# A change to a kernel

A Trainium2 kernel in raw Bass. Each change is traced through the code before it is run; then its result is given, and at the end why.

## The inputs

From the reference program:

~~~python
kernel_name = 'mk_recurrent_d1_jaxref_r8_281d79'
~~~

The reference program's inputs, by name, type and shape:

~~~text
L0_attn_x: float32 [16, 256, 128]
L0_attn_Wq: float32 [128, 128]
L0_attn_Aq: float32 [128, 8]
L0_attn_Bq: float32 [8, 128]
L0_attn_Wk: float32 [128, 128]
L0_attn_Ak: float32 [128, 8]
L0_attn_Bk: float32 [8, 128]
L0_attn_Wv: float32 [128, 128]
L0_attn_Av: float32 [128, 8]
L0_attn_Bv: float32 [8, 128]
L0_attn_Wp: float32 [128, 128]
L0_ffn_W1: float32 [8, 128, 512]
L0_ffn_b1: float32 [8, 512]
L0_ffn_W2: float32 [8, 512, 128]
L0_ffn_b2: float32 [8, 128]
L0_ffn_Wr: float32 [128, 8]
L0_ffn_br: float32 [8]
~~~

## The kernel

This version passes the check below. Parts that the changes do not touch are left out, as marked.

~~~python
from contextlib import ExitStack
import numpy as np
import concourse.bass as bass
import concourse.mybir as mybir
F32 = mybir.dt.float32
BF16 = mybir.dt.bfloat16
I32 = mybir.dt.int32
U32 = mybir.dt.uint32
ALU = mybir.AluOpType
ACT = mybir.ActivationFunctionType
AX = mybir.AxisListType
P = 128
NB, T, D = 16, 256, 128
NT = NB * T // P
H, DH = 16, 8
NP = H // 2
BLK = 64
NBLK = T // BLK
RANK = 8
LORA_SCALE = 16 / RANK
E, HID = 8, 512
# ... lines 22 to 25 left out
SLOT_TILES = (NB * T + E * (P - 1)) // P
# ... lines 27 to 29 left out
LN_GROUPS = (slice(0, 4), slice(4, 16), slice(16, NT))
# ... lines 31 to 41 left out
HALF = 64
# ... lines 43 to 48 left out
UNITS = ([(3, (p, p + 1)) for p in range(0, NP, 2)] + [(2, (p, p + 1)) for p in range(0, NP, 2)]
         + [(1, tuple(range(p, p + 4))) for p in (0, 4)] + [(0, tuple(range(NP)))])
NU = len(UNITS)
GROUPS = ((0, 1), (2, 3), (4, 5), (6, 7), (8, 9), (10,))
NG = len(GROUPS)
BURSTS = ((0, 1, 2, 3), (4, 5, 6, 7), (8, 9, 10))
NPV = len(BURSTS)
BURST_OF = {u: n for n, units in enumerate(BURSTS) for u in units}
# ... lines 57 to 63 stand in the diff
PLACES = [divmod(g, NG) for g in TURNS]
TILES_AT = {place: (t,) for t, place in enumerate(PLACES)}
SCATTER_TURNS = [n for n in range(ROWS_TURN + 3, TURNS[-1] + 1) if n % NG in (0, 2, 3, 5)] + [TURNS[-1]]
QUADS = (SLOT_TILES + 3) // 4
ROWS_PLACE = divmod(ROWS_TURN, NG)
TURN_AT = {PLACES[4 * q - 2]: q for q in range(2, QUADS)} | {ROWS_PLACE: 0, divmod(TURNS[4] - 1, NG): 1}
FETCH_AT = {divmod(ROWS_TURN - 4 + t, NG): (t,) for t in range(12)}
FETCH_AT |= {divmod(TURNS[4 * (t // 4) - 2] - (7, 6, 4, 3)[t % 4], NG): (t,) for t in range(12, SLOT_TILES)}
EXPERT_AT = {(0, g): g for g in range(NG)} | {(1, 1): 6, (1, 2): 7}
# ... lines 73 to 78 left out
LOGITS_AT = {divmod(g + 1, NG): ms for (_, g), ms in XT_AT.items()}
CHOOSE_AT, COUNT_AT, RANK_AT, SLOTS_AT = (1, 0), (1, 1), (1, 2), (1, 3)
TILE_HOT_AT = (1, 4)
ROW_HOT_AT = {(1, 5): 0, (2, 0): 1, (2, 1): 2, (2, 2): 3}
IDS_AT, TILE_EXPERTS_AT = (2, 3), (2, 4)
PROJECT_FIRST = {6: 2, 8: 3}
TURN_FIRST = {(0, 4): 2, (0, 7): 3, (0, 9): 4}
LOGITS_FIRST = {(0, 3): 0, (0, 5): 1, (0, 7): 2, (0, 9): 3, (1, 0): 4}
MOMENTS_FIRST = {(0, 3): (16,), (0, 4): (17,), (0, 5): (18,), (0, 6): (19, 20), (0, 7): (21,), (0, 8): (22, 23), (0, 9): (24, 25), (0, 10): (26, 27),
# ... lines 88 to 96 stand in the diff
LOAD_AT = {divmod(FIRST_LOAD + c, NG): c for c in range(CHUNKS)}
GATE_AT = {divmod(FIRST_LOAD + n, NG): c for c, n in enumerate((4, 5, 6, 8, 9, 10, 11, 12))}
PRODUCT_AT = {divmod(i * NG + g + 1, NG): c for (i, g), c in GATE_AT.items()}
GATED_AT = {divmod(FIRST_LOAD + n, NG): c for c, n in enumerate((6, 7, 8, 10, 12, 13, 14))}
STORE_AT = {divmod(i * NG + g + 1, NG): c for (i, g), c in GATED_AT.items()}
def bank_uses():
    vec, act = [], []
    for b in range(2):
        act.append(("xT", b))
        vec.append(("qk", b))
    act.append(("v", 0))
    for b in range(2):
        for u in range(NU):
            vec.append(("max", b, u))
            if b == 0 and u in PROJECT_FIRST:
                vec.append(("qk", PROJECT_FIRST[u]))
            if (b, u) in TURN_FIRST:
                act.append(("xT", TURN_FIRST[b, u]))
            if (b, u) in LOGITS_FIRST:
# ... lines 116 to 121 stand in the diff
                act.append(("scores", i, u))
                if i + 2 < NB:
                    vec.append(("max", i + 2, u))
            act += [("xT", m) for m in XT_AT.get((i, g), ())]
            vec += [("logits", m) for m in LOGITS_AT.get((i, g), ())]
            if i > 0 and g == TURN_O:
                vec.append(("o_tok", i - 1))
            if i + AHEAD < NB and g == PROJECT:
                vec.append(("qk", i + AHEAD))
            if i + 1 < NB and g == TURN_MAX:
# ... lines 132 to 139 stand in the diff
                act.append(("counts",))
            if (i, g) == RANK_AT:
                vec.append(("rank",))
            if (i, g) == IDS_AT:
                vec.append(("ids",))
            if (i, g) == CROW_AT:
                vec.append(("crow",))
            if (i, g) == CROW_SPREAD_AT:
                vec += [("crow", 0), ("crow", 1)]
            if (i, g) in TURN_AT:
                act.append(("rows", TURN_AT[i, g]))
            for t in TILES_AT.get((i, g), ()):
                if t < SLOT_TILES:
                    vec.append(("hidden", t))
                if t > 0:
                    vec.append(("y", t - 1))
    vec.append(("o_tok", NB - 1))
# ... lines 157 to 159 left out
def program(nc, x, w_dense, lora, br, b1, w_experts, const_f32, const_bf16, const_rows, zero_rows, out):
    x_tiles = x.rearrange("b (j p) d -> p (b j) d", p=P)
# ... lines 162 to 168 left out
    with ctx:
        def sb(name, shape, dt=F32):
            return ctx.enter_context(nc.sbuf_tensor(name, shape, dt))
# ... lines 172 to 180 left out
        of_half = cf[:, 2 * P + 50:2 * P + 52]
# ... lines 182 to 203 left out
        b2_sb = lora_sb[:, 6 * P:7 * P]
        br_sb = sb("br_sb", [P, E])
        b1_sb = sb("b1_sb", [P, E, NC_H])
        b1_flat = sb("b1_cols", [P, E * NC_H * E + 32 - E])
        b1_cols = b1_flat[:, 0:E * NC_H * E].rearrange("p (e c k) -> p e c k", e=E, c=NC_H)
# ... lines 209 to 214 stand in the diff
        stats = sb("stats", [P, NT, 6])
        ln = sb("ln", [P, 8, NT])
        rstd, nmr = sb("rstd", [P, NT]), sb("nmr", [P, NT])
        rem = sb("rem", [P, 2, 2, T])
        parts = sb("parts", [P, PART_BUFS, 3, 2, T], BF16)
# ... lines 220 to 230 left out
        qk_all = sb("qk_stack", [P, STACKS, NP, 2, T], BF16)
        q_all, k_all = qk_all[:, :, :, 0], qk_all[:, :, :, 1]
        q_stack, k_stack = ([a[:, s] for s in range(STACKS)] for a in (q_all, k_all))
        v_diag = [sb(f"v_diag{r}", [P, NBLK, NP, 32]) for r in range(2)]
        v_halves = [v[:, :, :, :].rearrange("p n h (c d) -> p (n h) c d", c=2) for v in v_diag]
        probs = sb("probs", [P, PROBS, 512])
        row_max = [sb(f"row_max{r}", [P, NBLK, NP]) for r in range(2)]
        nmax = [sb(f"nmax{r}", [P, NBLK, MAX_PARTS, NP], BF16) for r in range(2)]
        nmax_rem = sb("nmax_rem", [P, NBLK, NP])
        nmax_rem2 = sb("nmax_rem2", [P, NBLK, NP])
        nmaxT = [sb(f"nmaxT{r}", [2 * MAX_PARTS * NP, T], BF16) for r in range(2)]
# ... lines 242 to 257 left out
        y_slot = sb("y_slot", [P, 3, D])
        y_tok = xn_all
        gate_e = [w_slot[r][:, 0:CHUNK * D].rearrange("p (j d) -> p j d", d=D) for r in range(2)]
        names = """x_in0 x_in1 x_in2 x_in3 x_in4 dense_in ident_in constants_in masks_in later_in br_in b1_in b1_pad b1_spread nmax_r2 zero_src lora_ps w_eff_done experts_in
            var_done std_done nmr_done dve_seq xn_vec xn_pool xn_act lg_done part1_done part2_done part3_done
# ... lines 263 to 269 stand in the diff
        S = {n: sem(n) for n in names}
        vec_full, vec_empty = ([sem(f"vec_{n}{k}") for k in range(4)] for n in ("full", "empty"))
        act_full, act_empty = ([sem(f"act_{n}{k}") for k in range(3)] for n in ("full", "empty"))
        def wait(eng, name, value):
            if value > 0:
                eng.wait_ge(S[name], value)
# ... lines 276 to 289 left out
        def wait_act_emptied(eng, *key):
            k, use = ACTS[key]
            eng.wait_ge(act_empty[k], use + 1)
# ... lines 293 to 300 left out
        def load_const_rows(eng, c, s0, s1):
            for j in range(2):
                eng.dma_start(qk_all[CONST_SLOT + j::ROW_STEP, s0:s1].rearrange("x b p s t -> x b (p s t)"),
                              const_rows[j].unsqueeze(1).to_broadcast([P // ROW_STEP, s1 - s0, 2 * NP * T])).then_inc(S[f"const_rows{c}"], 16)
        block = ctx.enter_context(nc.Block())
        @block.sync
        def _(sp):
            def load_x(c, n0, n1):
                sp.dma_start(x_all[:, n0:n1, :], x_tiles[:, n0:n1, :]).then_inc(S[f"x_in{c}"], 16)
            load_x(0, 0, 4)
            sp.dma_start(cf[:, 0:P], const_f32[:, 0:P]).then_inc(S["ident_in"], 16)
            sp.wait_ge(S["dense_in"], 32)
            load_x(1, 4, 8)
            sp.dma_start(cb[:, 0:FIRST_CB], const_bf16[:, 0:FIRST_CB]).then_inc(S["masks_in"], 16)
            load_x(2, 8, 16)
            sp.dma_start(cf[:, P:], const_f32[:, P:]).then_inc(S["constants_in"], 16)
            def clear_max_rows(b):
                wait_act_emptied(sp, "scores", b - STACKS, NU - 1)
                sp.dma_start(q_all[FIRST_MAX::MAX_STEP, b % STACKS], zero_rows.rearrange("x (p t) -> x p t", p=NP)).then_inc(S[f"max_zeroed{b % 2}"], 16)
            def store_both(b, part):
                sp.wait_ge(S[f"part{part + 1}_done"], b + 1)
                for c in PLACES_BOTH[part]:
                    sp.dma_start(qk_all[c::ROW_STEP, b % STACKS].rearrange("x p s t -> x p (s t)"),
                                 parts[:, b % PART_BUFS, part].rearrange("p s t -> p (s t)")).then_inc(S[f"q{part + 1}_out{b % PART_BUFS}"], 16)
            def load_max_rows(b):
                wait_act_emptied(sp, "nmax", b)
                sp.dma_start(q_all[FIRST_MAX::MAX_STEP, b % STACKS], nmaxT[b % 2][:, :]).then_inc(S[f"max_in{b % 2}"], 16)
            def keep_rows(c):
                if c == 0:
                    sp.wait_ge(S["xn_vec"], len(NORM_VEC))
                    sp.wait_ge(S["xn_act"], len(NORM_ACT))
                sp.wait_ge(S["xn_pool"], len([n for n in NORM_POOL if n < 8 * (c + 1)]))
                sp.dma_start(xn_tiles[:, 8 * c:8 * (c + 1), :], xn_all[:, 8 * c:8 * (c + 1), :]).then_inc(S["rows_kept"], 16)
            for b in range(AHEAD):
                for part in range(3):
                    store_both(b, part)
                    store_q(sp, b, part)
                    if b >= K_ON_ACT:
                        store_k(sp, b, part)
                if b == 0:
                    load_x(3, 16, 24)
                    load_x(4, 24, 32)
                    load_const_rows(sp, 1, 1, 2)
                if b == 1:
                    load_const_rows(sp, 2, 2, STACKS)
                    sp.dma_start(cb[:, FIRST_CB:], const_bf16[:, FIRST_CB:]).then_inc(S["later_in"], 16)
            def load_expert(e):
                sp.dma_start(w_all[:, e, 0:NB1], w_experts[e]).then_inc(S["experts_in"], 16)
            def load_y(c):
                if c == 0:
                    for r in range(3):
                        sp.wait_ge(S[f"y_out{r}"], 16 * (SLOT_TILES // 3))
                tiles = slice(CHUNK * c, CHUNK * (c + 1))
                sp.dma_start(y_tok[:, tiles, :], y_tiles[:, tiles, :]).then_inc(S[f"gathered{c}"], 16)
            def store_out(c):
# ... lines 356 to 361 stand in the diff
                        if i + 3 >= STACKS:
                            clear_max_rows(i + 3)
                        store_both(i + 3, 0)
                        store_q(sp, i + 3, 0)
                        store_k(sp, i + 3, 0)
                    if i > 0 and g == 1 and i + 3 < NB:
                        store_both(i + 3, 1)
                        store_q(sp, i + 3, 1)
                        store_k(sp, i + 3, 1)
                    if g == TURN_MAX + 1:
                        if i + 1 < NB:
                            load_max_rows(i + 1)
                    if i > 0 and g == TURN_MAX + 2 and i + 3 < NB:
                        store_q(sp, i + 3, 2)
                        store_k(sp, i + 3, 2)
                    if (i, g) in EXPERT_AT:
# ... lines 378 to 383 stand in the diff
                        store_out(STORE_AT[i, g])
            for c in range(CHUNKS - 1):
                if c not in STORE_AT.values() or [at for at, n in STORE_AT.items() if n == c][0] >= (NB, 0):
                    store_out(c)
            sp.wait_ge(S["added_vec"], CHUNKS)
            sp.dma_start(out_tiles[:, NT - 4:NT - 2, :], y_tok[:, NT - 4:NT - 2, :]).then_inc(S["stored"], 16)
            sp.wait_ge(S["last_done"], 1)
            sp.dma_start(out_tiles[:, NT - 2:NT, :], y_tok[:, NT - 2:NT, :]).then_inc(S["stored"], 16)
            sp.wait_ge(S["stored"], (CHUNKS + 1) * 16)
        @block.gpsimd
        def _(pool):
# ... lines 395 to 401 left out
            def third_part(b):
                r = b % PART_BUFS
                wait(pool, f"q3_out{r}", 16 * COPIES[2] * (b // PART_BUFS))
                pool.wait_ge(S["part2_done"], b + 1)
                pool.tensor_tensor(parts[:, r, 2], rem[:, b % 2], parts[:, r, 1], ALU.subtract).then_inc(S["part3_done"], 1)
            def normalise(n):
                pool.tensor_scalar(xn_all[:, n, :], x_all[:, n, :], rstd[:, n:n + 1], nmr[:, n:n + 1], ALU.mult, ALU.add).then_inc(S["xn_pool"], 1)
            def fetch_rows(t):
                q = t // 4
                if t == 0:
                    pool.wait_ge(S["rows_done"], 1)
                    pool.wait_ge(S["rows_kept"], 16 * 4)
                if q >= 2:
# ... lines 415 to 420 stand in the diff
                                   ALU.mult).then_inc(S["tile_hot_done"], 1)
            def scatter_y(t):
                wait_vec_emptied(pool, "y", t)
                if t == 0:
                    pool.wait_ge(S["tokens_done"], 1)
                pool.indirect_dma_start(y_dram[:, :], bass.IndirectOffsetOnAxis(token_of[:, t:t + 1], axis=0),
                                        y_slot[:, t % 3, :], None).then_inc(S[f"y_out{t % 3}"], 16)
            def bias_columns():
                pool.wait_ge(S["b1_in"], 16)
                pool.tensor_scalar(w_all[:, :, NB1:CROW], b1_sb[:, :, :], -1.0, None, ALU.mult).then_inc(S["b1_done"], 1)
                pool.tensor_scalar(b1_cols, b1_sb[:, :, :].unsqueeze(3).to_broadcast([P, E, NC_H, E]), 0.0, None, ALU.max).then_inc(S["b1_spread"], 1)
                pool.wait_ge(S["b1_spread"], 1)
                flat = b1_flat[:, 0:E * NC_H * E]
                for c in range(NC_H):
                    pool.tensor_copy(flat[:, c * E::NC_H * E + 1][:, 0:E], b1_sb[:, :, c]).then_inc(S["b1_cols_done"], 1)
            def max_parts(b):
                r = b % 2
                for u in range(NU):
                    wait_vec_emptied(pool, "max", b, u)
                wait_act_full(pool, "nmax", b - 2)
                pool.tensor_scalar(nmax[r][:, :, 0, :], row_max[r][:, :, :], -1.0, None, ALU.mult).then_inc(S["nmax1"], 1)
# ... lines 442 to 444 left out
                pool.tensor_scalar(nmax[r][:, :, 1, :], nmax_rem[:, :, :], -1.0, None, ALU.mult).then_inc(S["nmax2"], 1)
# ... lines 446 to 448 left out
                pool.tensor_scalar(nmax[r][:, :, 2, :], nmax_rem2[:, :, :], -1.0, None, ALU.mult).then_inc(S["nmax3"], 1)
# ... lines 450 to 453 left out
            for r in range(2):
                pool.tensor_copy(v_halves[r][:, :, :, DH], of_half.unsqueeze(1).to_broadcast([P, NBLK * NP, 2])).then_inc(S["vd_one"], 1)
            pool.wait_ge(S["part3_done"], 1)
            pool.wait_ge(S["nmr_done"], 2)
            for n in range(6, 16):
                normalise(n)
# ... lines 460 to 465 stand in the diff
            for n in NORM_POOL:
                if n >= 16:
                    normalise(n)
            for i in range(NB):
                for g, units in enumerate(GROUPS):
# ... lines 471 to 473 left out
                    if g == PROJECT + 2 and i + AHEAD < NB:
                        third_part(i + AHEAD)
                    for t in range(SLOT_TILES):
                        if SCATTER_TURNS[t] == i * NG + g:
                            if g in (0, 3):
                                wait_act_full(pool, "scores", i, units[1])
                            elif TILES_AT[i, g][0] < SLOT_TILES:
                                wait_vec_full(pool, "hidden", TILES_AT[i, g][0])
                            scatter_y(t)
                    if g == 0 and 0 < i < NB - 1:
# ... lines 484 to 489 stand in the diff
            act.dma_start(dense[:, :], w_dense).then_inc(S["dense_in"], 16)
            act.wait_ge(S["zero_src"], 1)
            act.activation(ln[:, 7, 0:1], zeros[:, 0:1], ACT.Sqrt)
            def deviation(group):
                g = LN_GROUPS[group]
                act.wait_ge(S["var_done"], group + 1)
                act.activation(ln[:, 4, g], ln[:, 3, g], ACT.Sqrt, bias=eps[:, :], scale=1.0 / D).then_inc(S["std_done"], 1)
            def normalise(n):
                act.wait_ge(S["nmr_done"], 1 if n < 4 else 2)
                act.activation(xn_all[:, n, :], x_all[:, n, :], ACT.Identity, bias=nmr[:, n:n + 1], scale=rstd[:, n:n + 1]).then_inc(S["xn_act"], 1)
            def keep_xT(m):
                b0, b1 = XT[m]
                bank, emptied = wait_act_full(act, "xT", m)
                act.activation(xnT_all[:, b0:b1, :].rearrange("p b t -> p (b t)"), bank[:, 0:(b1 - b0) * T], ACT.Copy).then_inc(emptied, 1)
            def first_part(b):
                r = b % PART_BUFS
                bank, _ = wait_vec_full(act, "qk", b)
                wait(act, f"q1_out{r}", 16 * COPIES[0] * (b // PART_BUFS))
                act.activation(parts[:, r, 0], bank[:, :].rearrange("p (s t) -> p s t", s=2), ACT.Copy).then_inc(S["part1_done"], 1)
            def second_part(b):
                r = b % PART_BUFS
                wait_vec_emptied(act, "qk", b)
# ... lines 512 to 525 stand in the diff
                bank, emptied = wait_act_full(act, "nmax", b)
                act.activation(nmaxT[r][:, :], bank[0:2 * MAX_PARTS * NP, 0:T], ACT.Copy).then_inc(emptied, 1)
            def first_max_rows():
                wait_act_emptied(act, "nmax", 0)
                act.dma_start(q_all[FIRST_MAX::MAX_STEP, 0], nmaxT[0][:, :]).then_inc(S["max_in0"], 16)
            def counts():
                bank, emptied = wait_act_full(act, "counts")
                act.activation(tile_counts[:, :, :], bank[:, 0:2].unsqueeze(2).to_broadcast([P, 2, P]), ACT.Copy).then_inc(emptied, 1)
# ... lines 534 to 539 left out
            first_part(0)
            second_part(0)
            store_k(act, 0, 0)
            store_k(act, 0, 1)
            store_k(act, 0, 2)
            first_part(1)
# ... lines 546 to 553 stand in the diff
            store_k(act, 1, 2)
            act.dma_start(b1_sb[:, :, :], b1).then_inc(S["b1_in"], 16)
            keep_xT(2)
            first_part(2)
            keep_xT(3)
            second_part(2)
# ... lines 560 to 569 stand in the diff
                    wait_act_full(act, "s", b - 1)
                act.activation(o2T[:, :], bank[:, 0:2 * P], ACT.Copy).then_inc(emptied, 1)
            def out_s(b):
                bank, emptied = wait_act_full(act, "s", b)
                act.activation(s_all[:, 2 * b:2 * b + 2, :], bank[:, 0:2 * D].rearrange("p (j d) -> p j d", d=D), ACT.Copy, scale=0.5).then_inc(emptied, 1)
            def gate_tanh(c):
                tiles = slice(CHUNK * c, CHUNK * (c + 1))
                act.wait_ge(S[f"gathered{c}"], 16)
                wait(act, "gate_done", c - 1)
                act.activation(gate_e[c % 2], y_tok[:, tiles, :], ACT.Tanh, scale=0.5).then_inc(S["tanh_done"], 1)
            def turn_rows(q):
                bank, emptied = wait_act_full(act, "rows", q)
                tiles = min(4, SLOT_TILES - 4 * q)
                act.activation(xsT_slot[:, q % 2, 0:tiles, :].rearrange("p j k -> p (j k)"), bank[:, 0:tiles * P], ACT.Copy).then_inc(emptied, 1)
            def copy_weights(t):
# ... lines 585 to 587 left out
                act.activation(w_slot[t % 3], w_all[:, bass.ds(e, 1), :].rearrange("p o f -> p (o f)"), ACT.Copy).then_inc(S["w_done"], 1)
            def keep_crow():
                bank, emptied = wait_vec_full(act, "crow")
                act.activation(crow_sb[:, :], bank[:, 0:D], ACT.Copy).then_inc(emptied, 1)
            def spread_crow(h):
                bank, emptied = wait_vec_full(act, "crow", h)
                act.activation(w_all[:, 4 * h:4 * h + 4, CROW:WB], bank[:, :].rearrange("p (e d) -> p e d", d=D), ACT.Copy).then_inc(emptied, 1)
            def keep_o(b):
                act.wait_ge(S["pv_ps"], (b + 1) * NPV)
                if b > 0:
                    wait_vec_full(act, "o_tok", b - 1)
                act.activation(oT[:, :], pv_bank[:, :], ACT.Copy).then_inc(S["oT_done"], 1)
            for i in range(NB):
                for g, units in enumerate(GROUPS):
                    for u in units:
                        n, pairs, ln_u = lens(u)
                        w, m = ln_u * len(pairs), i * NU + u
                        if m >= PROBS:
                            act.wait_ge(S["pv_ps"], (m - PROBS) // NU * NPV + BURST_OF[(m - PROBS) % NU] + 1)
                        bank, emptied = wait_act_full(act, "scores", i, u)
                        act.activation(probs[:, m % PROBS, 0:w], bank[:, 0:w], ACT.Exp).then_inc(emptied, 1)
                    if i > 0 and g == 0:
                        keep_o(i - 1)
                    if i + AHEAD < NB:
                        if g == PROJECT:
                            first_part(i + AHEAD)
                        if g == PROJECT + 1:
                            second_part(i + AHEAD)
                    if i + 1 < NB and g == TURN_MAX:
# ... lines 617 to 624 stand in the diff
                        act.wait_ge(S["tile_expert_done"], 1)
                        act.wait_ge(S["b1_done"], 1)
                        act.wait_ge(S["experts_in"], 16 * E)
                        wait_vec_full(act, "ids")
                        copy_weights(0)
# ... lines 630 to 646 left out
        def _(dve):
# ... lines 648 to 652 left out
            def moments(c, n0, n1):
                dve.wait_ge(S[f"x_in{c}"], 16)
                for n in range(n0, n1):
                    last = dve.bn_stats(stats[:, n, :], x_all[:, n, :])
                return last
            def unit_max(b, u):
                n, pairs, ln_u = lens(u)
                bank, emptied = wait_vec_full(dve, "max", b, u)
                dve.tensor_reduce(row_max[b % 2][:, n, pairs[0]:pairs[-1] + 1],
                                  bank[:, 0:ln_u * len(pairs)].rearrange("p (c k) -> p c k", k=ln_u), AX.X, ALU.max).then_inc(emptied, 1)
# ... lines 663 to 670 left out
            def statistics(group):
# ... lines 672 to 676 left out
                follow(dve.tensor_tensor(ln[:, 1, g], ln[:, 1, g], ln[:, 1, g], ALU.mult), group, 0)
                dve.scalar_tensor_tensor(ln[:, 3, g], ln[:, 1, g], 0.25 * D, ln[:, 2, g], ALU.mult, ALU.add).then_inc(S["var_done"], 1)
                between(group, 1)
                dve.wait_ge(S["var_done"], group + 1)
                follow(dve.tensor_scalar(ln[:, 1, g], ln[:, 3, g], 1.0 / D, EPS, ALU.mult, ALU.add), group, 2)
                dve.wait_ge(S["std_done"], group + 1)
                follow(dve.reciprocal(ln[:, 5, g], ln[:, 4, g]), group, 3)
                follow(dve.tensor_tensor(ln[:, 6, g], ln[:, 5, g], ln[:, 5, g], ALU.mult), group, 4)
                follow(dve.scalar_tensor_tensor(ln[:, 6, g], ln[:, 6, g], -0.5, ln[:, 1, g], ALU.mult, ALU.mult), group, 5)
                follow(dve.scalar_tensor_tensor(rstd[:, g], ln[:, 6, g], 1.5, ln[:, 5, g], ALU.add, ALU.mult), group, 7)
                dve.scalar_tensor_tensor(nmr[:, g], ln[:, 0, g], -0.5, rstd[:, g], ALU.mult, ALU.mult).then_inc(S["nmr_done"], 1)
                dve.wait_ge(S["nmr_done"], group + 1)
            def normalise(n):
                dve.tensor_scalar(xn_all[:, n, :], x_all[:, n, :], rstd[:, n:n + 1], nmr[:, n:n + 1], ALU.mult, ALU.add).then_inc(S["xn_vec"], 1)
            def remainder(b):
                r = b % 2
                bank, emptied = wait_vec_full(dve, "qk", b)
                dve.wait_ge(S["part1_done"], b + 1)
                wait(dve, "part3_done", b - 1)
                dve.tensor_tensor(rem[:, r], bank[:, :].rearrange("p (s t) -> p s t", s=2), parts[:, b % PART_BUFS, 0], ALU.subtract).then_inc(emptied, 1)
# ... lines 697 to 701 left out
            for n in range(2):
                last = dve.scalar_tensor_tensor(w_eff[:, n, :], pv_bank[:, n * P:(n + 1) * P], LORA_SCALE, w_raw[:, n, :], ALU.mult, ALU.add)
            then(last)
            dve.tensor_scalar(w_eff[:, 0, :], w_eff[:, 0, :], float(DH) ** -0.5, None, ALU.mult).then_inc(S["w_eff_done"], 1)
            dve.scalar_tensor_tensor(w_v[:, :, :], pv_bank[:, 2 * P:3 * P].rearrange("p (a x) -> p a x", a=2), LORA_SCALE,
                                     w_raw[:, 2, :].rearrange("p (a x) -> p a x", a=2), ALU.mult, ALU.add).then_inc(S["w_eff_done"], 1)
# ... lines 708 to 711 left out
            dve.tensor_tensor(parts[:, 0, 2], rem[:, 0], parts[:, 0, 1], ALU.subtract).then_inc(S["part3_done"], 1)
# ... lines 713 to 715 left out
            def max_parts(b, n):
                r = b % 2
                if n == 0:
                    for u in range(NU):
                        wait_vec_emptied(dve, "max", b, u)
                    dve.wait_ge(S["nmax_zero"], 2)
                    dve.tensor_scalar(nmax[r][:, :, 0, :], row_max[r][:, :, :], -1.0, None, ALU.mult).then_inc(S["nmax1"], 1)
                if n == 1:
                    dve.wait_ge(S["nmax1"], b + 1)
                    dve.scalar_tensor_tensor(nmax_rem[:, :, :], row_max[r][:, :, :], -1.0, nmax[r][:, :, 0, :],
                                             ALU.mult, ALU.subtract).then_inc(S["nmax_r"], 1)
# ... lines 727 to 732 left out
            shape = [P, NT, E]
            m3 = [rt[:, c, :].rearrange("p (n e) -> p n e", e=E) for c in range(3)]
            iota3 = iota8.unsqueeze(1).to_broadcast(shape)
            def keep_logits(m):
                b0, b1 = XT[m]
                tiles = slice(2 * b0, 2 * b1)
                bank, emptied = wait_vec_full(dve, "logits", m)
# ... lines 740 to 742 left out
                dve.tensor_tensor(logits[:, tiles, :], bank[:, 0:2 * (b1 - b0) * E].rearrange("p (n e) -> p n e", e=E),
                                  br_sb[:, :].unsqueeze(1).to_broadcast([P, 2 * (b1 - b0), E]), ALU.add).then_inc(emptied, 1)
            def keep_xT(m):
                b0, b1 = XT[m]
                bank, emptied = wait_act_full(dve, "xT", m)
                dve.tensor_copy(xnT_all[:, b0:b1, :].rearrange("p b t -> p (b t)"), bank[:, 0:(b1 - b0) * T]).then_inc(emptied, 1)
            def choose():
# ... lines 750 to 752 left out
                then(dve.tensor_tensor(m3[0], logits[:, :, :], r32[:, 0, :].unsqueeze(2).to_broadcast(shape), ALU.is_equal))
                then(dve.tensor_tensor(m3[0], m3[0], iota3, ALU.mult))
                then(dve.tensor_reduce(r32[:, 1, :], m3[0], AX.X, ALU.min))
                dve.tensor_tensor(onehot_b[:, :, :], iota3, r32[:, 1, :].unsqueeze(2).to_broadcast(shape), ALU.is_equal).then_inc(S["onehot_done"], 1)
# ... lines 757 to 771 left out
            def token_slots():
                maxima_between(*SLOTS_AT, 0)
                bank, emptied = wait_vec_full(dve, "rank")
                dve.tensor_tensor(m3[1], bank[:, 0:NT * E].rearrange("p (n e) -> p n e", e=E),
                                  r8[:, 4, :].unsqueeze(1).to_broadcast(shape), ALU.add).then_inc(emptied, 1)
                wait_vec_emptied(dve, "rank")
                then(dve.tensor_tensor(m3[2], m3[1], onehot_b[:, :, :], ALU.mult))
# ... lines 779 to 783 left out
            def tile_onehot():
                hot = [P, NT, SLOT_ROWS]
                then(dve.tensor_tensor(tile_hot[:, :, 1, :], iota_slot.unsqueeze(1).to_broadcast(hot),
                                       r32[:, 4, :].unsqueeze(2).to_broadcast(hot), ALU.is_equal))
                dve.tensor_scalar(tile_hot[:, :, 0, :], tile_hot[:, :, 1, :], place1, None, ALU.mult).then_inc(S["tile_place_done"], 1)
# ... lines 789 to 793 left out
            def keep_ids():
                bank, emptied = wait_vec_full(dve, "ids")
                then(dve.tensor_copy(r40[:, 0, :], bank[:, 0:SLOT_ROWS]))
                dve.scalar_tensor_tensor(r40[:, 1, :], bank[:, SLOT_ROWS:2 * SLOT_ROWS], float(P), r40[:, 0, :], ALU.mult, ALU.add).then_inc(emptied, 1)
                wait_vec_emptied(dve, "ids")
                dve.tensor_scalar(from_row[:, :], r40[:, 1, :], -1.0, 0.0, ALU.add, ALU.max).then_inc(S["rows_done"], 1)
                then(dve.scalar_tensor_tensor(r40[:, 0, :], r40[:, 1, :], 0.0, spare_ids, ALU.is_equal, ALU.mult))
                dve.scalar_tensor_tensor(token_of[:, :], r40[:, 1, :], -1.0, r40[:, 0, :], ALU.add, ALU.add).then_inc(S["tokens_done"], 1)
            def tile_experts():
                te_shape = [1, SLOT_TILES, E]
                chained(dve.tensor_tensor(te_cmp[:, :, :], iota_tile.unsqueeze(2).to_broadcast(te_shape),
                                          r8[0:1, 2, :].unsqueeze(1).to_broadcast(te_shape), ALU.is_ge), TILE_EXPERTS_AT, 0)
# ... lines 806 to 808 left out
            for b in range(2):
                for u in range(NU):
# ... lines 811 to 824 left out
            def divide(b, second):
                k, use = VEC["o_tok", b]
                ov = vec_bank[k][:, :].rearrange("p (c k) -> p c k", k=16)
                if not second:
                    dve.wait_ge(vec_full[k], use + 1)
                    dve.reciprocal(rz[:, :], ov[:, :, DH]).then_inc(S["rz_done"], 1)
                else:
                    dve.wait_ge(S["rz_done"], b + 1)
                    if b > 0:
                        wait_act_full(dve, "o2T", b - 1)
                    dve.tensor_tensor(o_tok[:, :, :].rearrange("p j (c d) -> p (j c) d", d=DH), ov[:, :, 0:DH],
                                      rz[:, :].unsqueeze(2).to_broadcast([P, 2 * H, DH]), ALU.mult).then_inc(vec_empty[k], 1)
            def relu(t):
# ... lines 838 to 840 left out
                dve.tensor_tensor(hT[:, t % 2], vec_bank[k][:, :].rearrange("p (c k) -> p c k", c=NC_H),
                                  w_slot[t % 3][:, NB1:CROW].unsqueeze(2).to_broadcast([P, NC_H, P]), ALU.max).then_inc(vec_empty[k], 1)
            def keep_y(t):
                bank, emptied = wait_vec_full(dve, "y", t)
                wait(dve, f"y_out{t % 3}", 16 * (t // 3))
                dve.tensor_tensor(y_slot[:, t % 3, :], bank[:, 0:D], w_slot[t % 3][:, CROW:WB], ALU.add).then_inc(emptied, 1)
            def gate_product(c):
                tiles = slice(CHUNK * c, CHUNK * (c + 1))
                dve.wait_ge(S["tanh_done"], c + 1)
                dve.scalar_tensor_tensor(y_tok[:, tiles, :], gate_e[c % 2], 1.0, y_tok[:, tiles, :], ALU.add, ALU.mult).then_inc(S["gate_done"], 1)
            def gated(c, tiles):
                wait_act_emptied(dve, "s", (tiles.stop - 1) // 2)
                dve.wait_ge(S["gate_done"], c + 1)
# ... lines 854 to 859 stand in the diff
                    if i + 2 < NB and (i, g) not in (SLOTS_AT, TILE_EXPERTS_AT):
                        for u in units:
                            unit_max(i + 2, u)
                    if g == TURN_O and i > 0:
                        divide(i - 1, False)
                    if g < 2 and i == 0:
                        max_parts(1, 2 * g)
                    if g == TURN_O and i > 0:
# ... lines 868 to 888 left out
                    if g == PROJECT and i + AHEAD < NB:
# ... lines 890 to 897 left out
                    if (i, g) in GATED_AT:
                        c = GATED_AT[i, g]
                        gated(c, slice(CHUNK * c, CHUNK * (c + 1)))
                        add_x(c, slice(CHUNK * c, CHUNK * (c + 1)))
            divide(NB - 1, False)
            divide(NB - 1, True)
            gated(CHUNKS - 1, slice(NT - 4, NT - 2))
            add_x(CHUNKS - 1, slice(NT - 4, NT - 2))
            tiles = slice(NT - 2, NT)
            bank, _ = wait_act_full(dve, "s", NB - 1)
            then(dve.scalar_tensor_tensor(y_tok[:, tiles, :], bank[:, 0:2 * D].rearrange("p (j d) -> p j d", d=D), 0.5,
                                          y_tok[:, tiles, :], ALU.mult, ALU.mult))
            dve.tensor_tensor(y_tok[:, tiles, :], y_tok[:, tiles, :], x_all[:, tiles, :], ALU.add).then_inc(S["last_done"], 1)
        @block.tensor
        def _(pe):
# ... lines 913 to 924 left out
            def warm(count, bank):
                for n in range(count):
                    pe.matmul(bank[:, :], cold[:, 0:P], cold.unsqueeze(1).to_broadcast([P, 2, 2 * D]), start=True, stop=True)
# ... lines 928 to 944 left out
            def project(b):
                bank, full = begin_vec("qk", b)
                wait_act_emptied(pe, "xT", XT_OF[b])
                for n in range(2):
                    last = pe.matmul(bank[:, n * T:(n + 1) * T], w_eff[:, n, :], xnT_all[:, b, :], start=(n == 0), stop=True, skip_group_check=True)
                last.then_inc(full, 1)
            def project_v(b):
                bank, full = begin_act("v", b)
                for n in range(NBLK):
                    for a in range(2):
                        last = pe.matmul(bank[HALF * a:HALF * a + HALF, n * BLK:(n + 1) * BLK], xnT_all[:, b, n * BLK:(n + 1) * BLK],
                                         w_v[:, a, :], start=(n == 0), stop=True, skip_group_check=True)
                last.then_inc(full, 1)
# ... lines 958 to 998 left out
            def max_pair(b, u, c, bank):
                n, pairs, ln_u = lens(u)
                q, k, p = q_stack[b % STACKS], k_stack[b % STACKS], pairs[c]
                for a in range(2):
                    rows, to = slice(HALF * a, HALF * (a + 1)), slice(HALF * (1 - a), HALF * (2 - a))
                    pe.matmul(bank[to, c * ln_u:(c + 1) * ln_u], q[rows, p, n * BLK:(n + 1) * BLK], k[rows, p, 0:(n + 1) * BLK],
                              start=(c == 0), stop=False, skip_group_check=True)
            def max_mask(u, bank, full):
                n, pairs, ln_u = lens(u)
                for a in range(2):
                    rows, to = slice(HALF * a, HALF * (a + 1)), slice(HALF * (1 - a), HALF * (2 - a))
                    last = pe.matmul(bank[to, 0:ln_u * len(pairs)].rearrange("p (c k) -> p c k", k=ln_u)[:, :, n * BLK:], ident_b[rows, rows],
                                     mask_qk[rows].unsqueeze(1).to_broadcast([HALF, len(pairs), BLK]), start=False, stop=True,
                                     skip_group_check=True)
                last.then_inc(full, 1)
            def scores_pair(b, u, c, bank):
                n, pairs, ln_u = lens(u)
                kb = NBLK - 1 - n
                q, k, p = q_stack[b % STACKS], k_stack[b % STACKS], pairs[c]
                for a in range(2):
                    rows = slice(HALF * a, HALF * (a + 1))
                    pe.matmul(bank[rows, c * ln_u:(c + 1) * ln_u], k[rows, p, kb * BLK:(kb + 1) * BLK], q[rows, p, kb * BLK:],
                              start=(c == 0), stop=False, skip_group_check=True)
            def scores_mask(u, bank, full):
                n, pairs, ln_u = lens(u)
                for a in range(2):
                    rows = slice(HALF * a, HALF * (a + 1))
                    last = pe.matmul(bank[rows, 0:ln_u * len(pairs)].rearrange("p (c k) -> p c k", k=ln_u)[:, :, 0:BLK], ident_b[rows, rows],
                                     mask_kq[rows].unsqueeze(1).to_broadcast([HALF, len(pairs), BLK]), start=False, stop=True,
# ... lines 1028 to 1036 left out
            def scores(b, u):
# ... lines 1038 to 1046 left out
                for c in range(len(UNITS[u][1])):
                    scores_pair(b, u, c, bank)
                    if b + 2 < NB:
                        max_pair(b + 2, u, c, max_bank)
                scores_mask(u, bank, full)
                if b + 2 < NB:
# ... lines 1053 to 1060 stand in the diff
                    kb = NBLK - 1 - n
                    wait_act_emptied(pe, "scores", b, w)
                    for c, p in enumerate(pairs):
                        j, half = p % 4, p // 4
                        last = pe.matmul(pv_bank[32 * j:32 * j + 32, half * T + kb * BLK:(half + 1) * T], v_diag[b % 2][:, kb, p, :],
                                         probs[:, (b * NU + w) % PROBS, c * ln_u:(c + 1) * ln_u], start=(kb == 0 and half == 0), stop=(kb == NBLK - 1),
                                         skip_group_check=True)
                last.then_inc(S["pv_ps"], 1)
            def turn_max(b):
                pe.wait_ge(S["nmax3"], b + 1)
                bank, full = begin_act("nmax", b)
                for n in range(NBLK):
                    for a in range(2):
                        last = pe.matmul(bank[MAX_PARTS * NP * a:MAX_PARTS * NP * (a + 1), n * BLK:(n + 1) * BLK], nmax[b % 2][:, n].rearrange("p c h -> p (c h)"),
                                         ident_b[:, HALF * (1 - a):HALF * (2 - a)], start=(n == 0), stop=True, skip_group_check=True)
                last.then_inc(full, 1)
            def turn_o(b):
                pe.wait_ge(S["oT_done"], b + 1)
                bank, full = begin_vec("o_tok", b)
                for j in range(2):
                    for g in range(2):
                        last = pe.transpose(bank[:, (j * 2 + g) * P:(j * 2 + g + 1) * P], oT[:, g * T + j * P:g * T + (j + 1) * P], ident_f)
# ... lines 1083 to 1117 left out
            def constant_rows():
                pe.wait_ge(S["experts_in"], 16 * E)
                pe.wait_ge(S["b1_cols_done"], NC_H)
# ... lines 1121 to 1128 left out
            def spread_rows(h):
                wait_vec_emptied(pe, "crow")
                bank, full = begin_vec("crow", h)
                for e in range(4):
                    last = pe.matmul(bank[:, e * D:(e + 1) * D], own_row[:, 4 * h + e:4 * h + e + 1].to_broadcast([P, P]), crow_sb[:, :],
# ... lines 1134 to 1143 left out
            project_v(0)
# ... lines 1145 to 1149 left out
            for b in range(2):
                for u in range(NU):
# ... lines 1152 to 1154 left out
                    if (b, u) in TURN_FIRST:
                        warm(WARM_TURN.get((b, u), 0), pv_bank)
                        turn(TURN_FIRST[b, u])
                    if (b, u) in LOGITS_FIRST:
                        warm(2 * WARM_TURN.get((b, u), 0), pv_bank)
# ... lines 1160 to 1165 stand in the diff
            for i in range(NB):
                for g, units in enumerate(GROUPS):
                    for u in units:
                        scores(i, u)
                    if g in BURST_AT:
# ... lines 1171 to 1177 left out
                    if i > 0 and g == TURN_O:
                        turn_o(i - 1)
                    if i + AHEAD < NB and g == PROJECT:
                        project(i + AHEAD)
                    if i + 1 < NB and g == TURN_MAX:
# ... lines 1183 to 1190 stand in the diff
                        count_tiles()
                    if (i, g) == RANK_AT:
                        rank()
                    if (i, g) == IDS_AT:
                        slot_tokens()
# ... lines 1196 to 1207 left out
            values(NB - 1, NPV - 1)
# ... lines 1209 to 1211 left out
def shape_constants():
# ... lines 1213 to 1236 left out
    rise = slope.reshape(NP, 2).T[:, :, None] * np.arange(T)
    rise = rise.reshape(2, NP * T)
    cut, rest = [], rise
    for _ in range(3):
        cut.append(value(bf16_bits(rest)))
        rest = rest - cut[-1].astype(np.float64)
    q, k = np.zeros((2, 2, DH, NP * T)), np.zeros((2, 2, DH, NP * T))
# ... lines 1244 to 1247 left out
    rows = np.stack([a.reshape(2, 2 * DH, NP, T) for a in (q, k)], axis=3).reshape(2, 2 * DH, 2 * NP * T)
    return f, bf16_bits(b), bf16_bits(rows)
def kernel(L0_attn_x, L0_attn_Wq, L0_attn_Aq, L0_attn_Bq, L0_attn_Wk, L0_attn_Ak, L0_attn_Bk, L0_attn_Wv, L0_attn_Av,
# ... lines 1251 to 1253 left out
    def pair_order(w):
        w = np.asarray(w)
        return w.reshape(w.shape[0], NP, 2, DH).transpose(0, 2, 3, 1).reshape(w.shape[0], H * DH)
    def halves(w):
        w = np.asarray(w)
        return w.reshape(w.shape[0], NP, 2, DH).transpose(0, 2, 1, 3).reshape(w.shape[0], H * DH)
# ... lines 1260 to 1262 left out
    arrays = {
        "x": L0_attn_x,
        "w_dense": np.concatenate([pair_order(np.asarray(L0_attn_Wq).T), pair_order(np.asarray(L0_attn_Wk).T), halves(np.asarray(L0_attn_Wv).T),
                                   np.asarray(L0_attn_Wp).T, np.asarray(L0_ffn_Wr)], axis=1),
        "lora": np.concatenate([pair_order(np.asarray(L0_attn_Aq).T), pair_order(np.asarray(L0_attn_Ak).T), halves(np.asarray(L0_attn_Av).T),
# ... lines 1268 to 1270 left out
        "zero_rows": np.zeros((2 * MAX_PARTS, NP * T), np.uint16),
# ... lines 1272 to 1274 left out
    args = [nc.dram_tensor(n, a.shape, mybir.dt.from_np(a.dtype), kind="ExternalInput").ap() for n, a in arrays.items()]
    out = nc.dram_tensor("out", (NB, T, D), F32, kind="ExternalOutput").ap()
# ... lines 1277 to 1279 left out
~~~

## The check

Each version is built for the chip and then run in the instruction-level simulator with its race detector on. The run must end, and the outputs must be finite and agree with the reference within bounds. A version can fail by a data race, a semaphore race, a deadlock, NaN or inf, wrong values, a read of memory that it has not written, or a refusal by the build. The simulator fills memory that was never written with NaN and refuses most reads of bytes that still belong to an earlier tile.

## Change 1, to the kernel above

~~~diff
--- before.py
+++ after.py
@@ -57,7 +57,7 @@
 BURST_AT = {2: (0, 0), 4: (0, 1), 0: (1, 2)}
 PROBS = 8
 AHEAD = 4
-TURN_O, PROJECT, TURN_MAX, TURN_BACK, VALUES_OF, OUT = 1, 1, 2, 3, 3, 4
+TURN_O, PROJECT, TURN_MAX, TURN_BACK, FILL_V, OUT = 1, 1, 2, 3, 4, 4
 ROWS_TURN = 3 * NG + 2
 TILE_OFFSETS = (1, 2, 4, 5)
 TURNS = [ROWS_TURN + 1 + t if t < 4 else ROWS_TURN - 1 + t // 4 * NG + TILE_OFFSETS[t % 4] for t in range(SLOT_TILES + 1)]
@@ -88,9 +88,13 @@
                  (1, 0): (28, 29), (1, 1): (30,), (1, 2): (31,)}
 STATISTICS_FIRST = 3
 MAX_FIRST = (1, 2)
+V_FIRST = {(0, 1): 1, (1, 1): 2, (1, 3): 3, (1, 5): 4, (1, 7): 5, (1, 8): 6, (1, 9): 7}
+V_AT = {divmod(NG + n, NG): 8 + n for n in range(8)}
+X_AGAIN = 8
+X_AGAIN_AT = {(4 * c + 3, 2) if c < 3 else (14, 5): c for c in range(NT // X_AGAIN)}
 WARM_SCORES = {(1, 9): 1, (2, 7): 2}
 WARM_TURN = {(0, 9): 1}
-WARM_FIRST = [(0, u) for u in (0, 1, 2, 9, 10)] + [(1, u) for u in range(NU)]
+WARM_FIRST = [(0, u) for u in (0, 1, 2, 9, 10)] + [(1, u) for u in (0, 2, 4, 6, 10)]
 CHUNK = 4
 CHUNKS = NT // CHUNK
 FIRST_LOAD = TURNS[-1] + 2
@@ -116,6 +120,8 @@
                 vec.append(("logits", LOGITS_FIRST[b, u]))
             if (b, u) == MAX_FIRST:
                 act.append(("nmax", 0))
+            if (b, u) in V_FIRST:
+                act.append(("v", V_FIRST[b, u]))
     for i in range(NB):
         for g, units in enumerate(GROUPS):
             for u in units:
@@ -132,8 +138,8 @@
                 act.append(("nmax", i + 1))
             if i > 0 and g == TURN_BACK:
                 act.append(("o2T", i - 1))
-            if i + 1 < NB and g == VALUES_OF:
-                act.append(("v", i + 1))
+            if (i, g) in V_AT:
+                act.append(("v", V_AT[i, g]))
             if i > 0 and g == OUT:
                 act.append(("s", i - 1))
             if (i, g) == COUNT_AT:
@@ -209,6 +215,7 @@
         zeros = sb("zeros", [P, D])
         eps = sb("eps", [P, 1])
         x_all = sb("x_all", [P, NT, D])
+        v_kept = x_all[:, :, :].rearrange("p (b j) d -> p b (j d)", j=2)
         xn_all = sb("xn_all", [P, NT, D])
         xnT_all = sb("xnT_all", [P, NB, T])
         s_all = xnT_all[:, :, :].rearrange("p b (j d) -> p (b j) d", d=D)
@@ -263,7 +270,7 @@
             q1_out0 q1_out1 q1_out2 q1_out3 q2_out0 q2_out1 q2_out2 q2_out3 q3_out0 q3_out1 q3_out2 q3_out3 nmax_zero max_zeroed0 max_zeroed1
             const_rows0 const_rows1 const_rows2 vd_zero vd_one onehot_done slots_done tile_place_done tile_hot_done row_hot_done rows_done tokens_done rows_kept tile_expert_done
             max_in0 max_in1 nmax1 nmax_r nmax2 nmax3
-            v_half_done pv_ps oT_done rz_done b1_done b1_cols_done crow_diag_done
+            v_done x_again0 x_again1 x_again2 x_again3 pv_ps oT_done rz_done b1_done b1_cols_done crow_diag_done
             w_done xs_in0 xs_in1 xs_in2 xs_in3 xs_in4 xs_in5 xs_in6 xs_in7 y_out0 y_out1 y_out2
             gathered0 gathered1 gathered2 gathered3 gathered4 gathered5 gathered6 gathered7 tanh_done gate_done gated_done
             added_vec last_done stored""".split()
@@ -356,6 +363,9 @@
                 sp.wait_ge(S["added_vec"], c + 1)
                 tiles = slice(CHUNK * c, CHUNK * (c + 1))
                 sp.dma_start(out_tiles[:, tiles, :], y_tok[:, tiles, :]).then_inc(S["stored"], 16)
+            def load_x_again(c):
+                sp.wait_ge(S["v_done"], X_AGAIN // 2 * (c + 1))
+                sp.dma_start(x_all[:, X_AGAIN * c:X_AGAIN * (c + 1), :], x_tiles[:, X_AGAIN * c:X_AGAIN * (c + 1), :]).then_inc(S[f"x_again{c}"], 16)
             for i in range(NB):
                 for g in range(NG):
                     if i > 0 and g == 0 and i + 3 < NB:
@@ -378,6 +388,8 @@
                         load_expert(EXPERT_AT[i, g])
                     if (i, g) in KEEP_ROWS_AT:
                         keep_rows(KEEP_ROWS_AT[i, g])
+                    if (i, g) in X_AGAIN_AT:
+                        load_x_again(X_AGAIN_AT[i, g])
                     if (i, g) in LOAD_AT:
                         load_y(LOAD_AT[i, g])
                     if (i, g) in STORE_AT:
@@ -415,6 +427,12 @@
                     wait_act_full(pool, "rows", q - 2)
                 pool.indirect_dma_start(xs_slot[:, q % 2, t % 4, :], None, xn_dram[:, :],
                                         bass.IndirectOffsetOnAxis(from_row[:, t:t + 1], axis=0)).then_inc(S[f"xs_in{t % 8}"], 16)
+            def fill_v(b):
+                wait_act_emptied(pool, "v", b)
+                wait(pool, "pv_ps", (b - 1) * NPV)
+                shape = [P, NBLK * NP, 2, DH]
+                pool.tensor_tensor(v_halves[b % 2][:, :, :, 0:DH], v_kept[:, b, :].rearrange("p (c d) -> p c d", d=DH).unsqueeze(2).to_broadcast(shape),
+                                   of_half.unsqueeze(1).unsqueeze(3).to_broadcast(shape), ALU.mult).then_inc(S["v_done"], 1)
             def tile_numbers():
                 pool.wait_ge(S["tile_place_done"], 1)
                 pool.tensor_tensor(tile_hot[:, :, 1, :], tile_hot[:, :, 1, :], tile_ids.unsqueeze(2).to_broadcast([P, NT, SLOT_ROWS]),
@@ -460,6 +478,7 @@
                 if n == 8:
                     third_part(1)
             third_part(2)
+            fill_v(0)
             third_part(3)
             bias_columns()
             pool.wait_ge(S["nmr_done"], 3)
@@ -484,6 +503,8 @@
                         max_parts(i + 1)
                     if (i, g) == TILE_HOT_AT:
                         tile_numbers()
+                    if i + 1 < NB and g == FILL_V:
+                        fill_v(i + 1)
         @block.scalar
         def _(act):
             act.dma_start(lora_sb, lora).then_inc(S["dense_in"], 16)
@@ -512,14 +533,8 @@
                 wait(act, f"q2_out{r}", 16 * COPIES[1] * (b // PART_BUFS))
                 act.activation(parts[:, r, 1], rem[:, b % 2], ACT.Copy).then_inc(S["part2_done"], 1)
             def keep_v(b):
-                wait(act, "pv_ps", (b - 1) * NPV)
                 bank, emptied = wait_act_full(act, "v", b)
-                for a in range(2):
-                    half = slice(HALF * a, HALF * (a + 1))
-                    last = act.activation(v_halves[b % 2][half, :, a, 0:DH], bank[half, 0:T].rearrange("p (c d) -> p c d", d=DH), ACT.Copy)
-                    if a == 0:
-                        last.then_inc(S["v_half_done"], 1)
-                last.then_inc(emptied, 1)
+                act.activation(v_kept[:, b, :], bank[:, 0:T], ACT.Copy).then_inc(emptied, 1)
             def max_rows(b):
                 r = b % 2
                 wait(act, f"max_in{r}", 16 * (b // 2))
@@ -546,8 +561,8 @@
             deviation(1)
             second_part(1)
             store_k(act, 1, 0)
-            act.wait_ge(S["vd_one"], 2)
             keep_v(0)
+            keep_v(1)
             normalise(4)
             normalise(5)
             store_k(act, 1, 1)
@@ -560,10 +575,14 @@
             first_part(3)
             keep_xT(4)
             second_part(3)
+            keep_v(2)
             max_rows(0)
             first_max_rows()
+            keep_v(3)
             deviation(2)
             act.activation(ln[:, 7, 0:1], ln[:, 4, 0:1], ACT.Exp, scale=-1.0)
+            for b in range(4, 8):
+                keep_v(b)
             def out_o2T(b):
                 bank, emptied = wait_act_full(act, "o2T", b)
                 if b > 0:
@@ -617,8 +636,8 @@
                         max_rows(i + 1)
                     if i > 0 and g == TURN_BACK:
                         out_o2T(i - 1)
-                    if i + 1 < NB and g == VALUES_OF:
-                        keep_v(i + 1)
+                    if (i, g) in V_AT:
+                        keep_v(V_AT[i, g])
                     if i > 0 and g == OUT:
                         out_s(i - 1)
                     if (i, g) == FIRST_WEIGHTS_AT:
@@ -854,6 +873,7 @@
                 dve.tensor_tensor(y_tok[:, tiles, :], y_tok[:, tiles, :], s_all[:, tiles, :], ALU.mult).then_inc(S["gated_done"], 1)
             def add_x(c, tiles):
                 dve.wait_ge(S["gated_done"], c + 1)
+                dve.wait_ge(S[f"x_again{CHUNK * c // X_AGAIN}"], 16)
                 dve.tensor_tensor(y_tok[:, tiles, :], y_tok[:, tiles, :], x_all[:, tiles, :], ALU.add).then_inc(S["added_vec"], 1)
             for i in range(NB):
                 for g, units in enumerate(GROUPS):
@@ -1053,8 +1073,7 @@
                     max_mask(u, max_bank, max_full)
             def values(b, burst):
                 if burst == 0:
-                    pe.wait_ge(S["v_half_done"], b + 1)
-                    wait_act_emptied(pe, "v", b)
+                    pe.wait_ge(S["v_done"], b + 1)
                     wait(pe, "oT_done", b)
                 for w in BURSTS[burst]:
                     n, pairs, ln_u = lens(w)
@@ -1160,6 +1179,8 @@
                         route(LOGITS_FIRST[b, u])
                     if (b, u) == MAX_FIRST:
                         turn_max(0)
+                    if (b, u) in V_FIRST:
+                        project_v(V_FIRST[b, u])
                     if (b, u) in WARM_FIRST:
                         warm(1, pv_bank)
             warm(4, pv_bank)
@@ -1183,8 +1204,8 @@
                         turn_max(i + 1)
                     if i > 0 and g == TURN_BACK:
                         turn_o_back(i - 1)
-                    if i + 1 < NB and g == VALUES_OF:
-                        project_v(i + 1)
+                    if (i, g) in V_AT:
+                        project_v(V_AT[i, g])
                     if i > 0 and g == OUT:
                         out_project(i - 1)
                     if (i, g) == COUNT_AT:
~~~

### Trace

1. Hunks in order.
- Constants: `VALUES_OF` becomes `FILL_V = 4`. `V_FIRST`, `V_AT`, `X_AGAIN` and `X_AGAIN_AT` are new, and `WARM_FIRST` is thinner.
- `bank_uses`: the ("v", b) act-bank entries move.
- `v_kept` is a view of `x_all`.
- Semaphores: `v_half_done` goes; `v_done` and `x_again0..3` come.
- Sync: `load_x_again` reloads 8 tiles.
- GpSimd: `fill_v` writes `v_halves[b % 2]`, once before `third_part(3)` and then at g = 4.
- Scalar: `keep_v` copies a bank to `v_kept`; its calls move and the `vd_one` wait goes.
- Vector: `add_x` waits for `x_again`.
- Tensor: `values` waits for `v_done`; `project_v` moves.

2. Shapes of `fill_v`. `v_kept[:, b, :]` has 2*128 = 256 columns, seen as 32 x 8, then [P, 32, 1, 8] broadcast to [P, 32, 2, 8]. The output `v_halves[...][:, :, :, 0:DH]` has the same shape, since NBLK*NP = 32. `of_half` goes [P,2] to [P,1,2,1] and broadcasts. All operands are in SBUF, so GpSimd may take them. `project_v` puts block n at columns 64n, with 8 pairs of 8 inside, so c = 8n + p matches "p n h". The old code wrote half a only into column group a; the mask product gives the same bytes and 0 elsewhere. `keep_v` fills all 128 partitions and 256 columns first, so 0 never multiplies an unwritten NaN.

3. Does `keep_v(b)` overwrite x tiles still to be read? It writes tiles 2b and 2b+1. For b = 0 and 1 these are tiles 0 to 3, while Scalar's later `normalise(4)` and `normalise(5)` read others. A full "v" bank means `project_v(b)` read `xnT_all[:, b]`, which came from transposed `xn_all` tiles, which came from the normalise that read x. The moments precede `rstd`. Every x read of batch b by the moments and the normalise is therefore upstream of the copy.

4. Does Tensor have xnT before the early projections? `project_v` has no wait of its own. For b = 1, Tensor's own program order puts `project(1)` before `project_v(0)`, so `project(1)` waited. Batches 2 and 3 are projected at units 6 and 8 of b = 0, before (1,1) and (1,3). Batches 4 to 7 come at (1,5) to (1,9), ahead of `project(4)`. `LOGITS_FIRST` routes groups 3 and 4 at (0,9) and (1,0); `route` needs those xnT bytes, but its body and `XT` are left out. Batches 8 to 15 run at (1,0) to (2,1). `LOGITS_AT` is formed from turns of i = 0 plus one, so it ends by (1,0), where `CHOOSE_AT` needs all the logits. The printed places are consistent.

5. Bank order. The new act list starts xT0, xT1, v0, v1 (0,1), xT2, xT3, xT4, v2 (1,1), nmax0 (1,2), v3 (1,3), v4, v5, v6, v7. Scalar consumes v0, v1, xT2, xT3, xT4, v2, nmax0, v3, v4..v7: the same order. If the three banks are taken in turn, v3 (index 9) reuses xT4's bank, v4 reuses v2's and score 0 (index 14) reuses v5's, each emptied earlier by Scalar. In the main loop both lists place v after o2T and before s.

6. Can `keep_v(1)` block? Scalar stops until Tensor passes (0,1). Tensor needs stack 0, and `store_k(act, 0, ...)` was issued earlier. The vec list to that point is qk0, qk1, max00, max01, four entries for four banks. No later Scalar work is needed.

7. Can `keep_v(3)` before `deviation(2)` close a cycle with Vector waiting for `std_done` 3? Moments for tile 31 are at (1,2), so Vector has by then taken the maxima of at least (1,0). The vec list there is max(1,0), logits4, max(1,1), max(1,2), max(1,3), so max(1,3) reuses the bank four back, max(1,0), already emptied. `turn_max(0)` already had to finish before `deviation(2)`. Tensor reaches `project_v(3)`; no cycle. For v2, after `second_part(3)`, what Tensor still needs from Scalar, such as the stores of batch 1, is issued above.

8. `v_diag` reuse. `fill_v(b)` waits pv_ps >= 3(b-1), so all bursts of batches up to b-2 are complete. For b = 2 at (1,4) it needs 3; burst 2 of batch 0 runs at (1,0). For b = 15 at (14,4) it needs 42, from batches 0 to 13, whose last burst is at (14,0). `values(i, 0)` runs at (i,2) and needs fill i from (i-1,4). Pool's work ahead of it, such as `tile_numbers()` at (1,4) or scatter 0 at turn 23 waiting for y0 of turn 22, looks backwards.

9. Who orders the ones column now? Scalar's `vd_one` wait is gone, and Tensor waits only for `v_done` >= b+1. Both `vd_one` copies precede `fill_v(0)` on Pool. The Trainium skill's GPSIMD page says each core works through its instructions in turn, and an instruction completes when all eight cores are done. A finished `fill_v(0)` thus means that every core finished the copies. That page's warning concerns reads of another core's partitions; `fill_v` reads and writes each partition in place, and its input came from Scalar behind a semaphore. The zeroing lines and their `vd_zero` wait are left out; the `vd_one` copies overwrote zeroed bytes too, so that order must precede them. The old `v_half_done` shows each half counted separately, which leaves a small doubt about how the detector treats an earlier instruction on a queue. Vector's `w_eff` pair, with only `then(last)` before the first is rewritten, points to in-order completion being accepted.

10. Reload. `load_x_again(c)` waits v_done >= 4(c+1), meaning fills 0 to 4c+3 have read tiles 8c to 8c+7, exactly the range written. c = 0 at (3,2) needs 4, and fill 3 is at (2,4). c = 3 at (14,5) needs 16, and fill 15 is at (14,4). Sync issued `load_max_rows(15)` at (14,3), so nothing upstream waits behind it.

11. Readers of the reload. With SLOT_TILES = 39, TURNS[-1] = 19 + 54 + 5 = 78 and FIRST_LOAD = 80. Chunk 0 is added at 86 = (14,2) and uses `x_again0`; chunk 6 at 94 = (15,4) uses `x_again3`, issued near turn 89. The tail calls `add_x(7, ...)`, waiting for 28 // 8 = 3, and the final add of tiles 30 and 31 follows on Vector, covered by the same transfer. Each semaphore takes one transfer, so 16 means landed, as the Trainium skill's DMA page requires.

12. `s_all` shares `xnT_all`: `out_s(b)` writes batch b at (b+1, 4). At (1,4) it writes batch 0, while the late projections read 8 to 15. Projections have moved earlier, so this gap widened. The dropped warm matmuls carry no increment.

13. Weighing: shapes, bank order, block reuse and the reload close on printed lines. The riskiest new access is `keep_v` overwriting x through `v_kept`, closed by `wait_act_full(act, "v", b)` and, for the reload, by `dve.wait_ge(S[f"x_again..."], 16)`. Residual doubt lies in the ones column's implicit order and the unseen `XT` waits. The forecast is that the version passes.

Verdict before the run: it passes the check (chance of passing: 79 in 100).

### Result

The version passed the check. It also gave the right result on a Trainium2 chip.

## Why change 1 passed

A near version failed with a data race:

~~~text
RaceCondition: Serialization hazard (Pool instruction with Q7 core 4 reading SBUF partitions 64-79 then Pool instruction with Q7 core 0 reading SBUF partitions 64-79): the earlier instruction is Pool instruction #27 and engine Pool is only synchronized with Pool instructions through #22 when the current instruction issues; two Q7 cores both reading, or both writing, the same 16 SBUF partitions at the same time can corrupt data and hang the Pool engine (seen on trn2 hardware). Make the Pool engine wait for the earlier instruction's completion before it issues the current one.
Earlier instruction:
[cut]
~~~

From that version to this one:

~~~diff
--- before.py
+++ after.py
@@ -365,5 +365,5 @@
                 sp.dma_start(out_tiles[:, tiles, :], y_tok[:, tiles, :]).then_inc(S["stored"], 16)
             def load_x_again(c):
-                sp.wait_ge(S["v_done"], 2 * (X_AGAIN // 2) * (c + 1))
+                sp.wait_ge(S["v_done"], X_AGAIN // 2 * (c + 1))
                 sp.dma_start(x_all[:, X_AGAIN * c:X_AGAIN * (c + 1), :], x_tiles[:, X_AGAIN * c:X_AGAIN * (c + 1), :]).then_inc(S[f"x_again{c}"], 16)
             for i in range(NB):
@@ -431,7 +431,7 @@
                 wait_act_emptied(pool, "v", b)
                 wait(pool, "pv_ps", (b - 1) * NPV)
-                for a in range(2):
-                    half = slice(HALF * a, HALF * (a + 1))
-                    pool.tensor_copy(v_halves[b % 2][half, :, a, 0:DH], v_kept[half, b, :].rearrange("p (c d) -> p c d", d=DH)).then_inc(S["v_done"], 1)
+                shape = [P, NBLK * NP, 2, DH]
+                pool.tensor_tensor(v_halves[b % 2][:, :, :, 0:DH], v_kept[:, b, :].rearrange("p (c d) -> p c d", d=DH).unsqueeze(2).to_broadcast(shape),
+                                   of_half.unsqueeze(1).unsqueeze(3).to_broadcast(shape), ALU.mult).then_inc(S["v_done"], 1)
             def tile_numbers():
                 pool.wait_ge(S["tile_place_done"], 1)
@@ -1074,5 +1074,5 @@
             def values(b, burst):
                 if burst == 0:
-                    pe.wait_ge(S["v_done"], 2 * (b + 1))
+                    pe.wait_ge(S["v_done"], b + 1)
                     wait(pe, "oT_done", b)
                 for w in BURSTS[burst]:
~~~

The place most easily broken is how `fill_v` splits partitions over the Pool cores. The near version looped over `half = slice(HALF * a, HALF * (a + 1))`. With a = 1 its `tensor_copy` started at partition 64, so core 0 read partitions 64-79. An earlier instruction starting at partition 0 gives those partitions to core 4, which is the message's pair: core 4, then core 0, both reading 64-79, with Pool synchronized only through #22 while the earlier one is #27. The message does not name the code lines. The later one is the a = 1 copy: of the Pool instructions that differ between the two versions, only that one puts core 0 on partitions 64-79, and the version without it passed. The earlier is not the a = 0 copy, which covers 0-63 and so has no core 4; it is likely a full-height instruction such as `third_part(2)`.

This version issues one `pool.tensor_tensor` over `v_halves[b % 2][:, :, :, 0:DH]`, starting at partition 0. `of_half` now selects the half by multiplication, so core k keeps partitions 16k to 16k+15, as in the printed full-height Pool instructions, and in-place sharing across cores does not arise.

The deciding rule, that two Pool cores must not both read or both write the same 16 partitions without a completion wait, comes from the message. The GPSIMD page's warning covers only a read of what another core wrote. Simulator and chip both gave the right result.

The trace in hindsight. The forecast was right; Step 9 came closest to the deciding matter: it noted that `fill_v` works in place on each partition. It weighed only a read of another core's written data and never asked about start partitions, so the read-read hazard that the full-height form avoids was not named. Steps 3, 5, 8, 10 and 11 recount correctly, 39 tiles, turn 78 and the wait of 42 included. The pass settles, for the checker, step 9's doubt about the ones column without Scalar's `vd_one` wait, and step 4's about the unseen bodies. Step 9's remark on the `w_eff` pair was a guess, as `then` is left out; its account of the zeroing, step 2's claim about `of_half` values and step 4's on `route` and `XT` also rested on left-out lines.

To carry over. When work moves onto Pool, compare the start partition of each new operand with those of earlier Pool instructions not yet waited for: a slice starting at partition 64 gives partitions 64-79 to core 0, while a full-height instruction gives them to core 4.
